# A change to a kernel

A Trainium2 kernel in raw Bass. Each change is traced through the code before it is run; then its result is given, and at the end why.

## The inputs

The reference program's inputs, by name, type and shape:

~~~text
x: float32 [4, 512, 256]
ctx_1024: float32 [4, 512, 256]
g_xattn: float32 [1]
g_ffn: float32 [1]
L0_xattn_Wq: float32 [256, 256]
L0_xattn_bq: float32 [256]
L0_xattn_Wk: float32 [256, 256]
L0_xattn_bk: float32 [256]
L0_xattn_Wv: float32 [256, 256]
L0_xattn_bv: float32 [256]
L0_xattn_Wo: float32 [256, 256]
L0_xattn_bo: float32 [256]
L0_ffn_w_router: float32 [256, 8]
L0_ffn_fc1_w: float32 [8, 256, 512]
L0_ffn_fc2_w: float32 [8, 256, 256]
L0_ffn_gate_w: float32 [256, 512]
L0_ffn_up_w: float32 [256, 512]
L0_ffn_down_w: float32 [512, 256]
~~~

## The kernel

This version passes the check below. Parts that the changes do not touch are left out, as marked.

~~~python
from contextlib import ExitStack
import concourse.bass as bass
from concourse import mybir
P = 128
ALU = mybir.AluOpType
ACT = mybir.ActivationFunctionType
AX = mybir.AxisListType
F32 = mybir.dt.float32
BF16 = mybir.dt.bfloat16
U32 = mybir.dt.uint32
I32 = mybir.dt.int32
def flamingo_layer(nc, x, ctxT, g_xattn, g_ffn, WqT, bq, WkT, bk, WvT, bv, WoT, bo,
                   w_router, fc1_w, fc2_w, gate_w, up_w, down_w, out):
    B, S, D = x.shape
    H = 16
    DK = D // H
    T = B * S
    NT = T // P
    TB = S // P
    DC = D // P
    E = fc1_w.shape[0]
    I2 = fc1_w.shape[2]
    IE = I2 // 2
    ISH = gate_w.shape[1]
    IC = ISH // P
    G = 4
    NG = H // G
    GROUPS = B * NG
    TERMS = 6
    Q_PART = [0, 1, 2, 0, 1, 0]
    K_PART = [0, 0, 0, 1, 1, 2]
    KS = TERMS * DK
    KM = KS + 2
    VW = 2 * DK
    VS = DK + 1
    VROW = (H - 1) * VS + VW
    SLOTS = (2 * T + E * (P - 1)) // P
    UN = 3
    assert SLOTS % UN == 0
    PASSES = SLOTS // UN
    EPS = 1e-5
    q_scr = nc.dram_tensor("q_parts", (B, 3, D, S), BF16, kind="Internal").ap()
    k_scr = nc.dram_tensor("k_parts", (B, 3, D, S), BF16, kind="Internal").ap()
    CAP = T + P
    SPARE = SLOTS - 2 * T // P
    ROWS = E * CAP + SPARE * P
    slot_x = nc.dram_tensor("slot_x", (ROWS, D), F32, kind="Internal").ap()
    slot_y = nc.dram_tensor("slot_y", (SLOTS * P, D), F32, kind="Internal").ap()
    with ExitStack() as stack:
        def sb(name, shape, dt=F32):
            return stack.enter_context(nc.sbuf_tensor(name, shape, dt))
        def sem(name):
            return stack.enter_context(nc.semaphore(name))
        def sems(name, n):
            return [sem(f"{name}{i}") for i in range(n)]
        ident = sb("ident", [P, P])
        before = sb("before", [P, P])
        less = sb("less", [P, 2, P], BF16)
        ones = sb("ones", [P, P])
        W = {n: sb(f"w_{n}", [P, DC, D]) for n in "qkvo"}
# ... lines 61 to 69 left out
        gates = sb("gates", [P, 2])
        tg = sb("tg", [P, 2])
        X = sb("X", [P, NT, D])
        CH = sb("CH", [P, NT, D])
        ZERO = sb("ZERO", [P, D])
        stats = sb("stats", [P, NT, 6])
        mv = sb("mv", [P, NT, 2])
        var_eps = sb("var_eps", [P, NT])
# ... lines 78 to 81 left out
        R3 = sb("R3", [P, 8192])
        R4 = sb("R4", [P, NT * VROW + 1024])
        PS = stack.enter_context(nc.psum_tensor("PS", [P, 8, 512], F32))
        fc1 = R3[:, :].rearrange("p (c e n) -> p c e n", c=DC, e=E)
        XN = R2[:, 0:2048].rearrange("p (s t d) -> p s t d", s=2, t=TB)
        XNT = R2[:, 2048:4096].rearrange("p (s c n) -> p s c n", s=2, c=DC)
        CT = R2[:, 4096:6144].rearrange("p (s c n) -> p s c n", s=2, c=DC)
        QP = R3[:, 5120:8192].bitcast(BF16).rearrange("p (j a n) -> p j a n", j=4, a=3)
        QS = [R1[:, 1024 * g:1024 * (g + 1)].bitcast(BF16).rearrange("p (h n) -> p h n", h=G) for g in range(NG)]
        KST = [R1[:, 4096 + 1024 * g:4096 + 1024 * (g + 1)].bitcast(BF16).rearrange("p (h n) -> p h n", h=G)
               for g in range(NG)]
        PT = R2[:, :].rearrange("p (k h n) -> p k h n", k=TB, h=G)
        VA = R4[:, 0:NT * VROW].rearrange("p (t w) -> p t w", t=NT)
        OT = [R4[:, NT * VROW + 512 * i:NT * VROW + 512 * (i + 1)] for i in range(2)]
# ... lines 96 to 98 left out
        CTT = R2[:, 0:2048].rearrange("p (s c n) -> p s c n", s=2, c=DC)
        AO = R2[:, 2048:4096].rearrange("p (s n) -> p s n", s=4)
        CTT0 = R1[:, 5120:6144].rearrange("p (c n) -> p c n", c=DC)
        AO0 = R1[:, 4096:5120].rearrange("p (s n) -> p s n", s=2)
        H2T = R1[:, 0:4096].rearrange("p (c n) -> p c n", c=DC)
        SG = R2[:, 4096:5120].rearrange("p (s n) -> p s n", s=2)
        HS = R1[:, 4096:8192].rearrange("p (s c n) -> p s c n", s=2, c=IC)
        XG = R4[:, 0:768].rearrange("p (s d) -> p s d", s=UN)
        XGT = R4[:, 768:1536].rearrange("p (s d) -> p s d", s=UN)
        HE = R4[:, 1536:2304].rearrange("p (s d) -> p s d", s=UN)
        HET = R4[:, 2304:3072].rearrange("p (s d) -> p s d", s=UN)
        SE = R2[:, 5120:5888].rearrange("p (s d) -> p s d", s=UN)
        YE = R2[:, 5888:6656].rearrange("p (s d) -> p s d", s=UN)
        NGA = 8
        GA = R3[:, 0:2 * NGA * D].rearrange("p (s k d) -> p s k d", s=NGA, k=2)
        FO = R3[:, 4096:4096 + NGA * D].rearrange("p (s d) -> p s d", s=NGA)
        LG = sb("LG", [P, NT, E])
        mx8 = sb("mx8", [P, NT, 8])
        ix8 = sb("ix8", [P, NT, 8], U32)
        ixf = sb("ixf", [P, NT, 2])
        io8 = sb("io8", [P, E])
        io16 = sb("io16", [P, NT])
        io40 = sb("io40", [P, SLOTS])
        ecap = sb("ecap", [P, E])
        OH = sb("OH", [P, NT, 2, E])
        OHS = sb("OHS", [P, NT, E])
        PRE = sb("PRE", [P, NT + 1, E])
        RK = sb("RK", [P, TB, E])
        PM = sb("PM", [P, NT, 2, E])
        posf = sb("posf", [P, NT, 2])
        pos = sb("pos", [P, NT, 2], U32)
        back = sb("back", [P, NT, 2])
        pos_y = sb("pos_y", [P, NT, 2], U32)
        cnt_gt = sb("cnt_gt", [P, E, NT])
        tl = sb("tl", [P, 4, E])
        shift = sb("shift", [P, 2, E])
        hop = sb("hop", [1, E])
        ge = sb("ge", [1, 2, SLOTS, E])
        eidf = sb("eidf", [1, SLOTS])
        rowf = sb("rowf", [1, SLOTS])
        eid = sb("eid", [1, SLOTS], I32)
        row = sb("row", [1, SLOTS], I32)
        pad = sb("pad", [1, E], I32)
        sc = sb("sc", [P, 4, NT])
        scg = sb("scg", [P, 2, NT])
# ... lines 144 to 165 left out
        h2_ready, h2_t, h2t_ready, lg_done, lg_ready = (sem(n) for n in ("h2_ready", "h2_t", "h2t_ready", "lg_done", "lg_ready"))
        dve_route, chosen, ranked, placed = sem("dve_route"), sem("chosen"), sem("ranked"), sem("placed")
        counted, table_ready, gap_ready, exp_sc = sem("counted"), sem("table_ready"), sem("gap_ready"), sem("exp_sc")
        pos_y_ready = sem("pos_y_ready")
        zero_ready, zero_out, padded, scattered = sem("zero_ready"), sem("zero_out"), sem("padded"), sem("scattered")
        gu_done, silu_ready, hs_ready, down_done, base_ready = (sem(n) for n in ("gu_done", "silu_ready", "hs_ready", "down_done", "base_ready"))
        xg_in = sems("xg_in", UN)
        xg_t, xgt_ready, h1_done, se_ready, he_ready, he1 = (sem(n) for n in ("xg_t", "xgt_ready", "h1_done", "se_ready", "he_ready", "he1"))
        he_t, het_ready, y_done, y_ready = (sem(n) for n in ("he_t", "het_ready", "y_done", "y_ready"))
        y_out = sems("y_out", UN)
        ga_in = sems("ga_in", 2 * NGA)
        fo1, fo_ready = sem("fo1"), sem("fo_ready")
        fo_out = sems("fo_out", NGA)
        block = stack.enter_context(nc.Block())
        def wait(eng, s, n):
            if not isinstance(n, int) or n > 0:
                eng.wait_ge(s, n)
        def over_slots(eng, step):
            for it in range(2):
                for u in range(UN):
                    step(it, u, it == 0, False)
            with eng.Fori(2, PASSES - 1) as it:
                for u in range(UN):
                    step(it, u, False, False)
            for u in range(UN):
                step(PASSES - 1, u, False, True)
        EARLY = 4 * G
        def smax_schedule(i, kt):
            s = 4 * i + 6 + kt
            return s if s < GROUPS * G else None
        OUT_AT = TB + 1
        M2_AT = 2 * TB + 2
        BE = B - 2
        COMBINED = ((0, 1, 2, 2), (2, 2, 2, 0))
        AHEAD = 2
        def qk_bank(b, j):
            return 2 + j if b < B - 1 or j < 2 else j - 2
        def smax_bank(n):
            return 4 + n % 2 if n < EARLY else 3 + n % 3
        def ctt(b, c):
            return CTT[:, b % 2, c, :] if b else CTT0[:, c, :]
        def ctt_bank(b, c):
            return c if b else 4 + c
        def wo_bank(b, h):
            return 2 + h if b else 4 + h
        @block.sync
        def _(sp):
# ... lines 213 to 220 left out
            def store_parts(b):
                for j in range(4):
                    dst = k_scr if j < 2 else q_scr
                    sp.wait_ge(q3_ready, 4 * b + j + 1)
                    sp.dma_start(dst[b, :, (j % 2) * P:(j % 2 + 1) * P, :].rearrange("a p n -> p a n"), QP[:, j, :, :])\
                      .then_inc(qp_out[j], 16)
            def parts_stored(b):
                for j in range(4):
                    sp.wait_ge(qp_out[j], 16 * (b + 1))
# ... lines 230 to 239 left out
            def load_max(i):
                for part, s in ((0, m1_ready), (1, m2_ready)):
                    sp.wait_ge(s, i + 1)
                    sp.dma_start(QS[i % NG][KS + part:KS + part + 1, :, :].rearrange("p h n -> p (h n)"),
                                 mparts[:, i % 2, part, :]).then_inc(m_in[i % 2], 16)
# ... lines 245 to 255 left out
            for i in range(GROUPS):
# ... lines 257 to 270 left out
                        sp.dma_start(fc2[:, c, e, :], fc2_w[e, c * P:(c + 1) * P, :].rearrange("e p n -> p e n"))\
                          .then_inc(w_in["fc2"], 16)
                if i == 2 + E // 2:
                    sp.wait_ge(zero_ready, 1)
                    sp.dma_start(slot_x[E * CAP:ROWS, :].rearrange("(n p) d -> p n d", p=P),
                                 ZERO[:, :].unsqueeze(1).to_broadcast([P, SPARE, D])).then_inc(zero_out, 16)
            pad_row = [sp.alloc_register(f"pad_row_{e}") for e in range(E)]
            load_row = [sp.alloc_register(f"load_row_{u}") for u in range(UN)]
            def rows_at(register, last):
                return bass.ds(sp.snap(register, min_val=0, max_val=last), P)
            sp.wait_ge(table_ready, 3)
            for e in range(E):
                sp.reg_load(pad_row[e], pad[0:1, e:e + 1])
                sp.dma_start(slot_x[rows_at(pad_row[e], E * CAP - P), :], ZERO[:, :]).then_inc(padded, 16)
            for u in range(UN):
                sp.reg_load(load_row[u], row[0:1, u:u + 1])
            sp.wait_ge(zero_out, 16)
            sp.wait_ge(padded, 16 * E)
            sp.wait_ge(scattered, 16 * 2 * NT)
            for u in range(UN):
                sp.dma_start(XG[:, u, :], slot_x[rows_at(load_row[u], ROWS - P), :]).then_inc(xg_in[u], 16)
            def slot_dmas(it, u, first, last):
                j = it * UN + u
                if not last:
                    sp.reg_load(load_row[u], row[0:1, bass.ds(j + UN, 1)])
                    sp.wait_ge(xg_t, j + 1)
                    sp.dma_start(XG[:, u, :], slot_x[rows_at(load_row[u], ROWS - P), :]).then_inc(xg_in[u], 16)
                if not (first and u < 2):
                    store_result(j - 2, (u - 2) % UN)
            def store_result(j, u):
                sp.wait_ge(y_ready, j + 1)
                sp.dma_start(slot_y[bass.ds(j * P, P), :], YE[:, u, :]).then_inc(y_out[u], 16)
            over_slots(sp, slot_dmas)
            for j in (SLOTS - 2, SLOTS - 1):
                store_result(j, j % UN)
            for t in range(NT):
                b, q = divmod(t, TB)
                sp.wait_ge(fo_ready, t + 1)
                sp.dma_start(out[b, q * P:(q + 1) * P, :], FO[:, t % NGA, :]).then_inc(fo_out[t % NGA], 16)
            for n in range(NGA):
                sp.wait_ge(fo_out[n], 16 * (NT // NGA))
        @block.gpsimd
        def _(pool):
            nc.gpsimd.memset(ident[:, :], 0.0).then_inc(const_ready, 1)
            nc.gpsimd.memset(before[:, :], 1.0).then_inc(const_ready, 1)
            nc.gpsimd.memset(ones[:, :], 1.0).then_inc(consts, 1)
            nc.gpsimd.memset(minus_half[:, :], -0.5).then_inc(consts, 1)
            nc.gpsimd.memset(ZERO[:, :], 0.0).then_inc(zero_ready, 1)
            pool.wait_ge(const_ready, 2)
            nc.gpsimd.affine_select(out=ident[:, :], in_=ident[:, :], compare_op=ALU.not_equal, fill=1.0, base=0,
                                    pattern=[[-1, P]], channel_multiplier=1).then_inc(consts, 1)
            nc.gpsimd.affine_select(out=before[:, :], in_=before[:, :], compare_op=ALU.is_gt, fill=0.0, base=0,
                                    pattern=[[1, P]], channel_multiplier=-1).then_inc(consts, 1)
            nc.gpsimd.iota(io8[:, :], [[1, E]], base=0, channel_multiplier=0,
                           allow_small_or_imprecise_dtypes=True).then_inc(consts, 1)
            nc.gpsimd.iota(io16[:, :], [[P, NT]], base=0, channel_multiplier=0,
                           allow_small_or_imprecise_dtypes=True).then_inc(consts, 1)
            nc.gpsimd.iota(io40[:, :], [[1, SLOTS]], base=0, channel_multiplier=0,
                           allow_small_or_imprecise_dtypes=True).then_inc(consts, 1)
            nc.gpsimd.iota(ecap[:, :], [[CAP, E]], base=0, channel_multiplier=0,
                           allow_small_or_imprecise_dtypes=True).then_inc(consts, 1)
            nc.gpsimd.memset(PRE[:, 0, :], 0.0).then_inc(consts, 1)
            nc.gpsimd.memset(VA[:, :, :], 1.0).then_inc(va_ones, 1)
            pool.wait_ge(consts, 3)
            nc.gpsimd.tensor_scalar(less[:, 0, :], ident[:, :], -1.0, None, ALU.mult).then_inc(less_ready, 1)
            nc.gpsimd.tensor_scalar(less[:, 1, :], ident[:, :], -4.0, None, ALU.mult).then_inc(less_ready, 1)
            pool.wait_ge(va_ones, 1)
            for b in range(B):
                pool.wait_ge(ln_ve, b + 1)
                sl = slice(b * TB, (b + 1) * TB)
                nc.gpsimd.tensor_tensor(rstd[:, sl], var_eps[:, sl], minus_half[:, sl], ALU.pow).then_inc(ln_rstd, 1)
            for g in range(NG):
                pool.wait_ge(kones, g) if g else pool.wait_ge(ln_rstd, B)
                nc.gpsimd.memset(KST[g][KS:KM, :, :], 1.0).then_inc(kones, 1)
            pool.wait_ge(kones, NG)
            def rstd_second(b):
                pool.wait_ge(ln_ve, B + b + 1)
                sl = slice(b * TB, (b + 1) * TB)
                nc.gpsimd.tensor_tensor(rstd[:, sl], var_eps[:, sl], minus_half[:, sl], ALU.pow).then_inc(ln_rstd, 1)
            def scatter(b):
                pool.wait_ge(placed, b + 1)
                for t in range(b * TB, (b + 1) * TB):
                    for k in range(2):
                        nc.gpsimd.indirect_dma_start(slot_x, bass.IndirectOffsetOnAxis(ap=pos[:, t, k:k + 1], axis=0),
                                                     CH[:, t, :], None).then_inc(scattered, 16)
            for b in range(B - 1):
                rstd_second(b)
            scatter(0)
            rstd_second(B - 1)
            for b in range(1, B):
                scatter(b)
            pool.wait_ge(pos_y_ready, 1)
            for u in range(UN):
                pool.wait_ge(y_out[u], 16 * (SLOTS // UN))
            for t in range(NT):
                for k in range(2):
                    if t >= NGA:
                        pool.wait_ge(fo_ready, t - NGA + 1)
                    nc.gpsimd.indirect_dma_start(GA[:, t % NGA, k, :], None, slot_y,
                                                 bass.IndirectOffsetOnAxis(ap=pos_y[:, t, k:k + 1], axis=0))\
                        .then_inc(ga_in[2 * (t % NGA) + k], 16)
        @block.scalar
        def _(act):
            act.dma_start(X[:, 0:TB, :], x[0].rearrange("(t p) d -> p t d", p=P)).then_inc(x_in[0], 16)
# ... lines 375 to 383 left out
            def xnt_copy(b):
                if b >= 2:
                    act.wait_ge(qk_done, 4 * (b - 1))
                for c in range(DC):
                    act.wait_ge(xt_done, 2 * b + c + 1)
                    nc.scalar.copy(XNT[:, b % 2, c, :], PS[:, c, :]).then_inc(xnt_ready, 1)
            def bias_of(j):
                return bias_sc[:, 1 - j // 2, j % 2:j % 2 + 1]
            def scale_of(j):
                return 1.0 if j < 2 else 0.25
            def first_part(b, j):
                act.wait_ge(qk_done, 4 * b + j + 1)
                if b:
                    act.wait_ge(qp_out[j], 16 * b)
                nc.scalar.activation(QP[:, j, 0, :], PS[:, qk_bank(b, j), :], ACT.Identity, bias=bias_of(j),
                                     scale=scale_of(j)).then_inc(q1_ready, 1)
            def second_part(b, j):
                act.wait_ge(less1_done, 4 * b + j + 1)
                nc.scalar.activation(QP[:, j, 1, :], PS[:, qk_bank(b, j), :], ACT.Identity, bias=bias_of(j),
                                     scale=scale_of(j)).then_inc(q2_ready, 1)
# ... lines 404 to 419 left out
            def m_first(i):
                act.wait_ge(mt_done, i + 1)
                if i >= 2:
                    act.wait_ge(m_in[i % 2], 32 * (i // 2))
                nc.scalar.copy(mparts[:, i % 2, 0, :], PS[0:G * TB, 7, 0:P]).then_inc(m1_ready, 1)
            def out_copy(i):
                act.wait_ge(pv_done, TB * (i + 1))
                if i >= 2:
                    act.wait_ge(ot_t, i - 1)
                nc.scalar.copy(OT[i % 2], PS[:, 6, :]).then_inc(ot_ready, 1)
# ... lines 430 to 443 left out
            def ctt_first(b):
                act.wait_ge(ct_t, 2 * b + 1)
                if b >= 2:
                    act.wait_ge(wo_done, 2 * (b - 1))
                nc.scalar.copy(CTT[:, b % 2, 0, :], PS[:, 0, :]).then_inc(ctt_ready, 1)
            def h2t_first(b):
                act.wait_ge(h2_t, 2 * b + 1)
                nc.scalar.copy(H2T[:, 0, b * S:(b + 1) * S], PS[:, 4, :]).then_inc(h2t_ready, 1)
            def silu(b, c):
                n = IC * b + c
                act.wait_ge(gu_done, n + 1)
                if n >= 2:
                    act.wait_ge(hs_ready, n - 1)
                nc.scalar.activation(SG[:, n % 2, :], PS[:, 2 * (n % 2), :], ACT.Silu).then_inc(silu_ready, 1)
# ... lines 458 to 475 left out
            def hidden_copy(j, u):
                act.wait_ge(he_t, j + 1)
                nc.scalar.copy(HET[:, u, :], PS[:, 4, 0:IE]).then_inc(het_ready, 1)
# ... lines 479 to 494 left out
        def _(dve):
# ... lines 496 to 504 left out
            def normalise(b, n0, dst, ready):
                dve.wait_ge(ln_rstd, n0 + b + 1)
                for t in range(TB):
                    tt = b * TB + t
                    nc.vector.tensor_scalar(dst(t), X[:, tt, :], mv[:, tt, 0:1], rstd[:, tt:tt + 1],
                                            ALU.subtract, ALU.mult).then_inc(ready, 1)
            def one_max(n):
                s, qt = divmod(n, TB)
                i, j = divmod(s, G)
                dve.wait_ge(smax_done, n + 1)
                if n % 16 == 0 and i >= 2:
                    dve.wait_ge(mt_done, i - 1)
                nc.vector.tensor_reduce(nmax[:, i % 2, j * TB + qt:j * TB + qt + 1], PS[:, smax_bank(n), :], AX.X,
                                        ALU.max, negate=True).then_inc(max_ready, 1)
            early = iter(range(EARLY))
            def early_max(b):
                if b >= 3:
                    n = next(early, None)
                    if n is not None:
                        one_max(n)
            def third_part(b, j):
                dve.wait_ge(less2_done, 4 * b + j + 1)
                nc.vector.tensor_scalar(QP[:, j, 2, :], PS[:, qk_bank(b, j), :], 1.0 if j < 2 else 0.25,
                                        bias_sc[:, 1 - j // 2, j % 2:j % 2 + 1], ALU.mult, ALU.add).then_inc(q3_ready, 1)
# ... lines 529 to 561 left out
            def head_max(s):
                for qt in range(TB):
                    one_max(TB * s + qt)
            def m_second(i):
                dve.wait_ge(m1_ready, i + 1)
                nc.vector.tensor_tensor(mparts[:, i % 2, 1, :], PS[0:G * TB, 7, 0:P], mparts[:, i % 2, 0, :],
                                        ALU.subtract).then_inc(m2_ready, 1)
            def denominators(i):
                dve.wait_ge(ot_t, i + 1)
                if i >= 2:
                    dve.wait_ge(ctx_ready, i - 1)
                o = PS[:, 7, :].rearrange("p (q h w) -> p q h w", q=TB, h=G)
                nc.vector.reciprocal(rden[:, i % 2, :, :], o[:, :, :, DK]).then_inc(rden_ready, 1)
# ... lines 575 to 584 left out
            def ctt_second(b):
                dve.wait_ge(ct_t, 2 * b + 2)
                if b >= 2:
                    dve.wait_ge(wo_done, 2 * (b - 1))
                for c in range(DC) if b == 0 else (1,):
                    nc.vector.tensor_copy(ctt(b, c), PS[:, ctt_bank(b, c), :]).then_inc(ctt_ready, 1)
            def ao(n):
                return AO[:, n % 4, :] if n >= 2 else AO0[:, n, :]
# ... lines 593 to 606 left out
            def statistics(b):
                dve.wait_ge(x1_ready, 2 * b + 2)
                layernorm(b, B)
# ... lines 610 to 633 left out
            def h2t_second(b):
                dve.wait_ge(h2_t, 2 * b + 2)
                nc.vector.tensor_copy(H2T[:, 1, b * S:(b + 1) * S], PS[:, 5, :]).then_inc(h2t_ready, 1)
            def logits(b):
                dve.wait_ge(lg_done, b + 1)
                nc.vector.tensor_copy(LG[:, b * TB:(b + 1) * TB, :],
                                      PS[:, 6, 0:TB * E].rearrange("p (t e) -> p t e", t=TB)).then_inc(lg_ready, 1)
            def hidden(b, c):
                n = IC * b + c
                dve.wait_ge(silu_ready, n + 1)
                if b >= 2:
                    dve.wait_ge(down_done, 2 * (b - 1))
                nc.vector.tensor_tensor(HS[:, b % 2, c, :], SG[:, n % 2, :], PS[:, 2 * (n % 2) + 1, :], ALU.mult)\
                    .then_inc(hs_ready, 1)
            def shared_out(b, h):
                dve.wait_ge(down_done, 2 * b + h + 1)
                tt = slice(b * TB + 2 * h, b * TB + 2 * h + 2)
                nc.vector.scalar_tensor_tensor(out=X[:, tt, :], in0=PS[:, 6 + h, :].rearrange("p (t d) -> p t d", t=2),
                                               scalar=tg[:, 1:2], in1=X[:, tt, :], op0=ALU.mult, op1=ALU.add)\
                    .then_inc(base_ready, 1)
            chain = [0]
            def step(ins):
                chain[0] += 1
                ins.then_inc(dve_route, 1)
                dve.wait_ge(dve_route, chain[0])
            def many(instructions):
                for ins in instructions:
                    chain[0] += 1
                    ins.then_inc(dve_route, 1)
                dve.wait_ge(dve_route, chain[0])
            def choose(b):
                tiles = range(b * TB, (b + 1) * TB)
                sl = slice(b * TB, (b + 1) * TB)
                dve.wait_ge(lg_ready, b + 1)
                many(nc.vector.max(mx8[:, t, :], LG[:, t, :]) for t in tiles)
                many(nc.vector.max_index(ix8[:, t, :], mx8[:, t, :], LG[:, t, :]) for t in tiles)
                step(nc.vector.tensor_copy(ixf[:, sl, :], ix8[:, sl, 0:2]))
                step(nc.vector.tensor_tensor(OH[:, sl, :, :], io8[:, :].unsqueeze(1).unsqueeze(1).to_broadcast([P, TB, 2, E]),
                                             ixf[:, sl, :].unsqueeze(3).to_broadcast([P, TB, 2, E]), ALU.is_equal))
                step(nc.vector.tensor_tensor(OHS[:, sl, :], OH[:, sl, 0, :], OH[:, sl, 1, :], ALU.add))
                for t in tiles:
                    ins = nc.vector.tensor_tensor(PRE[:, t + 1, :], PRE[:, t, :], OHS[:, t, :], ALU.add)
                    if t == tiles[-1]:
                        ins.then_inc(chosen, 1)
                        dve.wait_ge(chosen, b + 1)
                    else:
                        step(ins)
            def place(b):
                sl = slice(b * TB, (b + 1) * TB)
                dve.wait_ge(ranked, b + 1)
                step(nc.vector.tensor_tensor(RK[:, :, :], PS[:, 7, b * TB * E:(b + 1) * TB * E].rearrange("p (t e) -> p t e", t=TB),
                                             ecap[:, :].unsqueeze(1).to_broadcast([P, TB, E]), ALU.add))
                step(nc.vector.tensor_tensor(PM[:, sl, :, :], OH[:, sl, :, :],
                                             RK[:, :, :].unsqueeze(2).to_broadcast([P, TB, 2, E]), ALU.mult))
                step(nc.vector.tensor_reduce(posf[:, sl, :], PM[:, sl, :, :], AX.X, ALU.add))
                nc.vector.tensor_copy(pos[:, sl, :], posf[:, sl, :]).then_inc(placed, 1)
                dve.wait_ge(placed, b + 1)
            def tabulate():
                dve.wait_ge(counted, 1)
                total = PS[:, 7, NT * E:(NT + 1) * E]
                step(nc.vector.tensor_tensor(cnt_gt[:, :, :], total.unsqueeze(2).to_broadcast([P, E, NT]),
                                             io16[:, :].unsqueeze(1).to_broadcast([P, E, NT]), ALU.is_gt))
                nc.vector.tensor_tensor(pad[:, :], PS[0:1, 7, NT * E:(NT + 1) * E], ecap[0:1, :], ALU.add).then_inc(table_ready, 1)
                step(nc.vector.tensor_reduce(tl[:, 0, :], cnt_gt[:, :, :], AX.X, ALU.add))
                src = 0
                for n, d in enumerate((1, 2, 4)):
                    to = n + 1
                    many([nc.vector.tensor_copy(tl[:, to, 0:d], tl[:, src, 0:d]),
                          nc.vector.tensor_tensor(tl[:, to, d:E], tl[:, src, d:E], tl[:, src, 0:E - d], ALU.add)])
                    src = to
                many([nc.vector.tensor_scalar(hop[:, :], tl[0:1, 0, :], -float(P), float(CAP), ALU.mult, ALU.add),
                      nc.vector.tensor_tensor(ge[:, 0, :, :], io40[0:1, :].unsqueeze(2).to_broadcast([1, SLOTS, E]),
                                              tl[0:1, 3, :].unsqueeze(1).to_broadcast([1, SLOTS, E]), ALU.is_ge)])
                many([nc.vector.tensor_tensor(ge[:, 1, :, :], ge[:, 0, :, :],
                                              hop[:, :].unsqueeze(1).to_broadcast([1, SLOTS, E]), ALU.mult),
                      nc.vector.tensor_reduce(eidf[:, :], ge[:, 0, :, :], AX.X, ALU.add)])
                step(nc.vector.tensor_reduce(rowf[:, :], ge[:, 1, :, :], AX.X, ALU.add))
                nc.vector.scalar_tensor_tensor(out=row[:, :], in0=io40[0:1, :], scalar=float(P), in1=rowf[:, :],
                                               op0=ALU.mult, op1=ALU.add).then_inc(table_ready, 1)
                nc.vector.tensor_scalar(eid[:, :], eidf[:, :], float(E - 1), None, ALU.min).then_inc(table_ready, 1)
            def place_results():
                step(nc.vector.tensor_tensor(shift[:, 0, :], tl[:, 3, :], tl[:, 0, :], ALU.subtract))
                step(nc.vector.scalar_tensor_tensor(out=shift[:, 1, :], in0=shift[:, 0, :], scalar=float(P), in1=ecap[:, :],
                                                    op0=ALU.mult, op1=ALU.subtract))
                step(nc.vector.tensor_tensor(PM[:, :, :, :].rearrange("p t k e -> p (t k) e"), OH[:, :, :, :].rearrange("p t k e -> p (t k) e"),
                                             shift[:, 1, :].unsqueeze(1).to_broadcast([P, 2 * NT, E]), ALU.mult))
                step(nc.vector.tensor_reduce(back[:, :, :], PM[:, :, :, :], AX.X, ALU.add))
                nc.vector.tensor_tensor(pos_y[:, :, :], posf[:, :, :], back[:, :, :], ALU.add).then_inc(pos_y_ready, 1)
            dve.wait_ge(consts, 9)
            for b in range(B):
                if b:
# ... lines 725 to 729 left out
                    statistics(b)
                if b:
                    logits(b - 1)
                normalise(b, B, lambda t: CH[:, b * TB + t, :], h2_ready)
                if b:
                    choose(b - 1)
                if b >= 2:
# ... lines 737 to 743 left out
            choose(B - 1)
            nc.vector.tensor_tensor(sc[:, 0, :], mx8[:, :, 1], mx8[:, :, 0], ALU.subtract).then_inc(gap_ready, 1)
            for c in range(AHEAD + 1, IC):
                hidden(0, c)
            place(B - 1)
            tabulate()
            hidden(1, 0)
            place_results()
            for h in range(2):
                shared_out(0, h)
            for b in range(1, BE):
# ... lines 755 to 763 left out
            step(nc.vector.tensor_scalar(scg[:, 1, :], sc[:, 0, :], tg[:, 1:2], None, ALU.mult))
            def slot_result(it, u):
                dve.wait_ge(y_done, it * UN + u + 1)
                wait(dve, y_out[u], it * 16)
                nc.vector.tensor_copy(YE[:, u, :], PS[:, 5 + u, 0:D]).then_inc(y_ready, 1)
            def slot_products(it, u, first, last):
                j = it * UN + u
                dve.wait_ge(se_ready, j + 1)
                wait(dve, he_t, j - UN + 1)
                nc.vector.tensor_tensor(HE[:, u, :], SE[:, u, :], PS[:, 1 + u, IE:I2], ALU.mult).then_inc(he_ready, 1)
                if u == UN - 1:
                    slot_result(it, 0)
                elif not first:
                    slot_result(it - 1, u + 1)
            over_slots(dve, slot_products)
            for u in (1, 2):
                slot_result(PASSES - 1, u)
            def combine(t):
                n = t % NGA
                dve.wait_ge(ga_in[2 * n], 16 * (t // NGA + 1))
                dve.wait_ge(ga_in[2 * n + 1], 16 * (t // NGA + 1))
                dve.wait_ge(base_ready, 2 * (t // TB + 1))
                nc.vector.scalar_tensor_tensor(out=X[:, t, :], in0=GA[:, n, 0, :], scalar=scg[:, 0, t:t + 1],
                                               in1=X[:, t, :], op0=ALU.mult, op1=ALU.add).then_inc(fo1, 1)
                dve.wait_ge(fo1, t + 1)
                if t >= NGA:
                    dve.wait_ge(fo_out[n], 16 * (t // NGA))
                nc.vector.scalar_tensor_tensor(out=FO[:, n, :], in0=GA[:, n, 1, :], scalar=scg[:, 1, t:t + 1],
                                               in1=X[:, t, :], op0=ALU.mult, op1=ALU.add).then_inc(fo_ready, 1)
            done = iter(range(NT))
            for b, tiles_after in zip(range(BE, B), COMBINED):
                for c in range(IC):
                    hidden(b, c)
                    if c == 0 and b > BE:
                        for h in range(2):
                            shared_out(b - 1, h)
                    for _ in range(tiles_after[c]):
                        combine(next(done))
            for h in range(2):
                shared_out(B - 1, h)
            for t in done:
                combine(t)
        @block.tensor
        def _(pe):
            mm = nc.tensor.matmul
# ... lines 809 to 832 left out
            def early_scores(b):
                if b >= 3:
                    n = next(early, None)
                    if n is not None:
                        scores_for_max(n)
            def less_first(b, j):
                pe.wait_ge(q1_ready, 4 * b + j + 1)
                mm(PS[:, qk_bank(b, j), :], less[:, j // 2, :], QP[:, j, 0, :], start=False, stop=True, skip_group_check=True).then_inc(less1_done, 1)
            def less_second(b, j):
                pe.wait_ge(q2_ready, 4 * b + j + 1)
                mm(PS[:, qk_bank(b, j), :], less[:, j // 2, :], QP[:, j, 1, :], start=False, stop=True, skip_group_check=True).then_inc(less2_done, 1)
# ... lines 844 to 887 left out
            def max_transpose(i):
                pe.wait_ge(max_ready, TB * G * (i + 1))
                if i == 0:
                    pe.wait_ge(va_ready, TB * B)
                if i >= 2:
                    pe.wait_ge(ctx_ready, i - 1)
                nc.tensor.transpose(PS[0:G * TB, 7, 0:P], nmax[:, i % 2, :], ident[:, :]).then_inc(mt_done, 1)
# ... lines 895 to 905 left out
            def out_transpose(i):
                pe.wait_ge(ot_ready, i + 1)
                pe.wait_ge(m2_ready, min(i + 2, GROUPS))
                wait(pe, ctx_ready, i)
                for qt in range(TB):
                    last = nc.tensor.transpose(PS[:, 7, qt * P:(qt + 1) * P], OT[i % 2][:, qt * P:(qt + 1) * P], ident[:, :])
                last.then_inc(ot_t, 1)
# ... lines 913 to 945 left out
                def scores(kt, j):
                    n = G * (TB * i + kt) + j
                    if n >= 3:
                        pe.wait_ge(exp_done, n - 2)
                    mm(PS[:, n % 3, :], KST[g][0:KM, j, kt * P:(kt + 1) * P], QS[g][0:KM, j, :],
                       start=True, stop=True).then_inc(st_done, 1)
# ... lines 952 to 1030 left out
            def count():
                pe.wait_ge(placed, B)
                mm(PS[:, 7, NT * E:(NT + 1) * E], ones[:, :], PRE[:, NT, :], start=True, stop=True).then_inc(counted, 1)
# ... lines 1034 to 1069 left out
            def expert_of(register):
                return bass.ds(pe.snap(register, min_val=0, max_val=E - 1), 1)
            def transpose_rows(it, u):
                pe.wait_ge(xg_in[u], (it + 1) * 16)
                wait(pe, xgt_ready, it * UN + u)
                for c in range(DC):
                    last = nc.tensor.transpose(PS[:, 0, c * P:(c + 1) * P], XG[:, u, c * P:(c + 1) * P], ident[:, :])
                last.then_inc(xg_t, 1)
            def transpose_hidden(j, u):
                pe.wait_ge(he_ready, j + 1)
                wait(pe, het_ready, j)
                for c in range(IE // P):
                    last = nc.tensor.transpose(PS[:, 4, c * P:(c + 1) * P], HE[:, u, c * P:(c + 1) * P], ident[:, :])
                last.then_inc(he_t, 1)
# ... lines 1084 to 1129 left out
_INS = ['x', 'ctx_1024T', 'g_xattn', 'g_ffn', 'WqT', 'bq', 'WkT', 'bk', 'WvT', 'bv', 'WoT', 'bo',
        'w_router', 'fc1_w', 'fc2_w', 'gate_w', 'up_w', 'down_w']
def kernel(**inputs):
# ... lines 1133 to 1136 left out
    B, S, D = a['x'].shape
# ... lines 1138 to 1148 left out
    for name, v in zip(_INS, laid):
        v = _np.ascontiguousarray(v)
        arrays[f"in_{name}_dram"] = v
        args.append(nc.dram_tensor(f"in_{name}_dram", v.shape, mybir.dt.from_np(v.dtype), kind="ExternalInput").ap())
    args.append(nc.dram_tensor("out_dram", (B, S, D), F32, kind="ExternalOutput").ap())
# ... lines 1154 to 1157 left out
~~~

## The check

Each version is built for the chip and then run in the instruction-level simulator with its race detector on. The run must end, and the outputs must be finite and agree with the reference within bounds. A version can fail by a data race, a semaphore race, a deadlock, NaN or inf, wrong values, a read of memory that it has not written, or a refusal by the build. The simulator fills memory that was never written with NaN and refuses most reads of bytes that still belong to an earlier tile.

## Change 1, to the kernel above

~~~diff
--- before.py
+++ after.py
@@ -44,8 +44,9 @@
     CAP = T + P
     SPARE = SLOTS - 2 * T // P
     ROWS = E * CAP + SPARE * P
-    slot_x = nc.dram_tensor("slot_x", (ROWS, D), F32, kind="Internal").ap()
-    slot_y = nc.dram_tensor("slot_y", (SLOTS * P, D), F32, kind="Internal").ap()
+    DT = D + 2
+    slot_x = nc.dram_tensor("slot_x", (ROWS, DT), F32, kind="Internal").ap()
+    token_y = nc.dram_tensor("token_y", (2 * T + SLOTS * P, D), F32, kind="Internal").ap()
     with ExitStack() as stack:
         def sb(name, shape, dt=F32):
             return stack.enter_context(nc.sbuf_tensor(name, shape, dt))
@@ -70,8 +71,8 @@
         gates = sb("gates", [P, 2])
         tg = sb("tg", [P, 2])
         X = sb("X", [P, NT, D])
-        CH = sb("CH", [P, NT, D])
-        ZERO = sb("ZERO", [P, D])
+        CH = sb("CH", [P, NT, DT])
+        ZERO = sb("ZERO", [P, DT])
         stats = sb("stats", [P, NT, 6])
         mv = sb("mv", [P, NT, 2])
         var_eps = sb("var_eps", [P, NT])
@@ -103,15 +104,13 @@
         H2T = R1[:, 0:4096].rearrange("p (c n) -> p c n", c=DC)
         SG = R2[:, 4096:5120].rearrange("p (s n) -> p s n", s=2)
         HS = R1[:, 4096:8192].rearrange("p (s c n) -> p s c n", s=2, c=IC)
-        XG = R4[:, 0:768].rearrange("p (s d) -> p s d", s=UN)
+        XG = R4[:, 3072:3072 + UN * DT].rearrange("p (s d) -> p s d", s=UN)
         XGT = R4[:, 768:1536].rearrange("p (s d) -> p s d", s=UN)
         HE = R4[:, 1536:2304].rearrange("p (s d) -> p s d", s=UN)
         HET = R4[:, 2304:3072].rearrange("p (s d) -> p s d", s=UN)
         SE = R2[:, 5120:5888].rearrange("p (s d) -> p s d", s=UN)
         YE = R2[:, 5888:6656].rearrange("p (s d) -> p s d", s=UN)
-        NGA = 8
-        GA = R3[:, 0:2 * NGA * D].rearrange("p (s k d) -> p s k d", s=NGA, k=2)
-        FO = R3[:, 4096:4096 + NGA * D].rearrange("p (s d) -> p s d", s=NGA)
+        GA = R3[:, :].rearrange("p (t k d) -> p t k d", t=NT, k=2)
         LG = sb("LG", [P, NT, E])
         mx8 = sb("mx8", [P, NT, 8])
         ix8 = sb("ix8", [P, NT, 8], U32)
@@ -127,14 +126,14 @@
         PM = sb("PM", [P, NT, 2, E])
         posf = sb("posf", [P, NT, 2])
         pos = sb("pos", [P, NT, 2], U32)
-        back = sb("back", [P, NT, 2])
-        pos_y = sb("pos_y", [P, NT, 2], U32)
+        spill = sb("spill", [P, SLOTS])
+        destf = sb("destf", [P, SLOTS])
+        dest = sb("dest", [P, SLOTS], U32)
         cnt_gt = sb("cnt_gt", [P, E, NT])
         tl = sb("tl", [P, 4, E])
-        shift = sb("shift", [P, 2, E])
         hop = sb("hop", [1, E])
-        ge = sb("ge", [1, 2, SLOTS, E])
-        eidf = sb("eidf", [1, SLOTS])
+        ge = sb("ge", [P, 2, SLOTS, E])
+        eidf = sb("eidf", [P, SLOTS])
         rowf = sb("rowf", [1, SLOTS])
         eid = sb("eid", [1, SLOTS], I32)
         row = sb("row", [1, SLOTS], I32)
@@ -166,16 +165,15 @@
         h2_ready, h2_t, h2t_ready, lg_done, lg_ready = (sem(n) for n in ("h2_ready", "h2_t", "h2t_ready", "lg_done", "lg_ready"))
         dve_route, chosen, ranked, placed = sem("dve_route"), sem("chosen"), sem("ranked"), sem("placed")
         counted, table_ready, gap_ready, exp_sc = sem("counted"), sem("table_ready"), sem("gap_ready"), sem("exp_sc")
-        pos_y_ready = sem("pos_y_ready")
+        tokens_in, token_of, dest_ready, combined = (sem(n) for n in ("tokens_in", "token_of", "dest_ready", "combined"))
         zero_ready, zero_out, padded, scattered = sem("zero_ready"), sem("zero_out"), sem("padded"), sem("scattered")
         gu_done, silu_ready, hs_ready, down_done, base_ready = (sem(n) for n in ("gu_done", "silu_ready", "hs_ready", "down_done", "base_ready"))
         xg_in = sems("xg_in", UN)
         xg_t, xgt_ready, h1_done, se_ready, he_ready, he1 = (sem(n) for n in ("xg_t", "xgt_ready", "h1_done", "se_ready", "he_ready", "he1"))
         he_t, het_ready, y_done, y_ready = (sem(n) for n in ("he_t", "het_ready", "y_done", "y_ready"))
         y_out = sems("y_out", UN)
-        ga_in = sems("ga_in", 2 * NGA)
-        fo1, fo_ready = sem("fo1"), sem("fo_ready")
-        fo_out = sems("fo_out", NGA)
+        ga_in = sems("ga_in", B)
+        tile_ready, out_done = sem("tile_ready"), sem("out_done")
         block = stack.enter_context(nc.Block())
         def wait(eng, s, n):
             if not isinstance(n, int) or n > 0:
@@ -195,8 +193,8 @@
             return s if s < GROUPS * G else None
         OUT_AT = TB + 1
         M2_AT = 2 * TB + 2
-        BE = B - 2
-        COMBINED = ((0, 1, 2, 2), (2, 2, 2, 0))
+        BE = B - 1
+        COMBINED = (0, 2, 3, 0)
         AHEAD = 2
         def qk_bank(b, j):
             return 2 + j if b < B - 1 or j < 2 else j - 2
@@ -271,9 +269,9 @@
                         sp.dma_start(fc2[:, c, e, :], fc2_w[e, c * P:(c + 1) * P, :].rearrange("e p n -> p e n"))\
                           .then_inc(w_in["fc2"], 16)
                 if i == 2 + E // 2:
-                    sp.wait_ge(zero_ready, 1)
+                    sp.wait_ge(zero_ready, 3)
                     sp.dma_start(slot_x[E * CAP:ROWS, :].rearrange("(n p) d -> p n d", p=P),
-                                 ZERO[:, :].unsqueeze(1).to_broadcast([P, SPARE, D])).then_inc(zero_out, 16)
+                                 ZERO[:, :].unsqueeze(1).to_broadcast([P, SPARE, DT])).then_inc(zero_out, 16)
             pad_row = [sp.alloc_register(f"pad_row_{e}") for e in range(E)]
             load_row = [sp.alloc_register(f"load_row_{u}") for u in range(UN)]
             def rows_at(register, last):
@@ -294,28 +292,37 @@
                 if not last:
                     sp.reg_load(load_row[u], row[0:1, bass.ds(j + UN, 1)])
                     sp.wait_ge(xg_t, j + 1)
+                    sp.wait_ge(dest_ready, j + 1)
                     sp.dma_start(XG[:, u, :], slot_x[rows_at(load_row[u], ROWS - P), :]).then_inc(xg_in[u], 16)
-                if not (first and u < 2):
-                    store_result(j - 2, (u - 2) % UN)
-            def store_result(j, u):
-                sp.wait_ge(y_ready, j + 1)
-                sp.dma_start(slot_y[bass.ds(j * P, P), :], YE[:, u, :]).then_inc(y_out[u], 16)
             over_slots(sp, slot_dmas)
-            for j in (SLOTS - 2, SLOTS - 1):
-                store_result(j, j % UN)
-            for t in range(NT):
-                b, q = divmod(t, TB)
-                sp.wait_ge(fo_ready, t + 1)
-                sp.dma_start(out[b, q * P:(q + 1) * P, :], FO[:, t % NGA, :]).then_inc(fo_out[t % NGA], 16)
-            for n in range(NGA):
-                sp.wait_ge(fo_out[n], 16 * (NT // NGA))
+            for u in range(UN):
+                sp.wait_ge(y_out[u], 16 * (SLOTS // UN))
+            for b in range(B):
+                sp.dma_start(GA[:, b * TB:(b + 1) * TB, :, :].rearrange("p t k d -> p t (k d)"),
+                             token_y[2 * b * S:2 * (b + 1) * S, :].rearrange("(t p k) d -> p t (k d)", p=P, k=2))\
+                  .then_inc(ga_in[b], 16)
+            for n in range(NT // 2):
+                b, h = divmod(n, 2)
+                if b < BE:
+                    sp.wait_ge(tile_ready, 2 * n + 2)
+                else:
+                    sp.wait_ge(base_ready, n + 1)
+                sp.dma_start(out[b, 2 * h * P:2 * (h + 1) * P, :].rearrange("(t p) d -> p t d", p=P),
+                             X[:, 2 * n:2 * n + 2, :]).then_inc(out_done, 16)
+            sp.wait_ge(out_done, 16 * (NT // 2))
         @block.gpsimd
         def _(pool):
             nc.gpsimd.memset(ident[:, :], 0.0).then_inc(const_ready, 1)
             nc.gpsimd.memset(before[:, :], 1.0).then_inc(const_ready, 1)
             nc.gpsimd.memset(ones[:, :], 1.0).then_inc(consts, 1)
             nc.gpsimd.memset(minus_half[:, :], -0.5).then_inc(consts, 1)
-            nc.gpsimd.memset(ZERO[:, :], 0.0).then_inc(zero_ready, 1)
+            nc.gpsimd.memset(ZERO[:, 0:D], 0.0).then_inc(zero_ready, 1)
+            nc.gpsimd.memset(ZERO[:, D:D + 1], 4.0 * T).then_inc(zero_ready, 1)
+            nc.gpsimd.memset(ZERO[:, D + 1:DT], -1.0).then_inc(zero_ready, 1)
+            nc.gpsimd.iota(spill[:, :], [[P, SLOTS]], base=2 * T, channel_multiplier=1,
+                           allow_small_or_imprecise_dtypes=True).then_inc(tokens_in, 1)
+            nc.gpsimd.iota(CH[:, :, D], [[2 * P, NT]], base=0, channel_multiplier=2,
+                           allow_small_or_imprecise_dtypes=True).then_inc(tokens_in, 1)
             pool.wait_ge(const_ready, 2)
             nc.gpsimd.affine_select(out=ident[:, :], in_=ident[:, :], compare_op=ALU.not_equal, fill=1.0, base=0,
                                     pattern=[[-1, P]], channel_multiplier=1).then_inc(consts, 1)
@@ -348,6 +355,7 @@
                 sl = slice(b * TB, (b + 1) * TB)
                 nc.gpsimd.tensor_tensor(rstd[:, sl], var_eps[:, sl], minus_half[:, sl], ALU.pow).then_inc(ln_rstd, 1)
             def scatter(b):
+                pool.wait_ge(tokens_in, 2)
                 pool.wait_ge(placed, b + 1)
                 for t in range(b * TB, (b + 1) * TB):
                     for k in range(2):
@@ -359,16 +367,11 @@
             rstd_second(B - 1)
             for b in range(1, B):
                 scatter(b)
-            pool.wait_ge(pos_y_ready, 1)
-            for u in range(UN):
-                pool.wait_ge(y_out[u], 16 * (SLOTS // UN))
-            for t in range(NT):
-                for k in range(2):
-                    if t >= NGA:
-                        pool.wait_ge(fo_ready, t - NGA + 1)
-                    nc.gpsimd.indirect_dma_start(GA[:, t % NGA, k, :], None, slot_y,
-                                                 bass.IndirectOffsetOnAxis(ap=pos_y[:, t, k:k + 1], axis=0))\
-                        .then_inc(ga_in[2 * (t % NGA) + k], 16)
+            for j in range(SLOTS):
+                pool.wait_ge(dest_ready, j + 1)
+                pool.wait_ge(y_ready, j + 1)
+                nc.gpsimd.indirect_dma_start(token_y, bass.IndirectOffsetOnAxis(ap=dest[:, j:j + 1], axis=0),
+                                             YE[:, j % UN, :], None).then_inc(y_out[j % UN], 16)
         @block.scalar
         def _(act):
             act.dma_start(X[:, 0:TB, :], x[0].rearrange("(t p) d -> p t d", p=P)).then_inc(x_in[0], 16)
@@ -668,6 +671,7 @@
                 many(nc.vector.max(mx8[:, t, :], LG[:, t, :]) for t in tiles)
                 many(nc.vector.max_index(ix8[:, t, :], mx8[:, t, :], LG[:, t, :]) for t in tiles)
                 step(nc.vector.tensor_copy(ixf[:, sl, :], ix8[:, sl, 0:2]))
+                step(nc.vector.tensor_copy(CH[:, sl, D + 1], ixf[:, sl, 0]))
                 step(nc.vector.tensor_tensor(OH[:, sl, :, :], io8[:, :].unsqueeze(1).unsqueeze(1).to_broadcast([P, TB, 2, E]),
                                              ixf[:, sl, :].unsqueeze(3).to_broadcast([P, TB, 2, E]), ALU.is_equal))
                 step(nc.vector.tensor_tensor(OHS[:, sl, :], OH[:, sl, 0, :], OH[:, sl, 1, :], ALU.add))
@@ -702,23 +706,15 @@
                           nc.vector.tensor_tensor(tl[:, to, d:E], tl[:, src, d:E], tl[:, src, 0:E - d], ALU.add)])
                     src = to
                 many([nc.vector.tensor_scalar(hop[:, :], tl[0:1, 0, :], -float(P), float(CAP), ALU.mult, ALU.add),
-                      nc.vector.tensor_tensor(ge[:, 0, :, :], io40[0:1, :].unsqueeze(2).to_broadcast([1, SLOTS, E]),
-                                              tl[0:1, 3, :].unsqueeze(1).to_broadcast([1, SLOTS, E]), ALU.is_ge)])
-                many([nc.vector.tensor_tensor(ge[:, 1, :, :], ge[:, 0, :, :],
+                      nc.vector.tensor_tensor(ge[:, 0, :, :], io40[:, :].unsqueeze(2).to_broadcast([P, SLOTS, E]),
+                                              tl[:, 3, :].unsqueeze(1).to_broadcast([P, SLOTS, E]), ALU.is_ge)])
+                many([nc.vector.tensor_tensor(ge[0:1, 1, :, :], ge[0:1, 0, :, :],
                                               hop[:, :].unsqueeze(1).to_broadcast([1, SLOTS, E]), ALU.mult),
                       nc.vector.tensor_reduce(eidf[:, :], ge[:, 0, :, :], AX.X, ALU.add)])
-                step(nc.vector.tensor_reduce(rowf[:, :], ge[:, 1, :, :], AX.X, ALU.add))
+                step(nc.vector.tensor_reduce(rowf[:, :], ge[0:1, 1, :, :], AX.X, ALU.add))
                 nc.vector.scalar_tensor_tensor(out=row[:, :], in0=io40[0:1, :], scalar=float(P), in1=rowf[:, :],
                                                op0=ALU.mult, op1=ALU.add).then_inc(table_ready, 1)
-                nc.vector.tensor_scalar(eid[:, :], eidf[:, :], float(E - 1), None, ALU.min).then_inc(table_ready, 1)
-            def place_results():
-                step(nc.vector.tensor_tensor(shift[:, 0, :], tl[:, 3, :], tl[:, 0, :], ALU.subtract))
-                step(nc.vector.scalar_tensor_tensor(out=shift[:, 1, :], in0=shift[:, 0, :], scalar=float(P), in1=ecap[:, :],
-                                                    op0=ALU.mult, op1=ALU.subtract))
-                step(nc.vector.tensor_tensor(PM[:, :, :, :].rearrange("p t k e -> p (t k) e"), OH[:, :, :, :].rearrange("p t k e -> p (t k) e"),
-                                             shift[:, 1, :].unsqueeze(1).to_broadcast([P, 2 * NT, E]), ALU.mult))
-                step(nc.vector.tensor_reduce(back[:, :, :], PM[:, :, :, :], AX.X, ALU.add))
-                nc.vector.tensor_tensor(pos_y[:, :, :], posf[:, :, :], back[:, :, :], ALU.add).then_inc(pos_y_ready, 1)
+                nc.vector.tensor_scalar(eid[:, :], eidf[0:1, :], float(E - 1), None, ALU.min).then_inc(table_ready, 1)
             dve.wait_ge(consts, 9)
             for b in range(B):
                 if b:
@@ -730,7 +726,7 @@
                     statistics(b)
                 if b:
                     logits(b - 1)
-                normalise(b, B, lambda t: CH[:, b * TB + t, :], h2_ready)
+                normalise(b, B, lambda t: CH[:, b * TB + t, 0:D], h2_ready)
                 if b:
                     choose(b - 1)
                 if b >= 2:
@@ -748,7 +744,6 @@
             place(B - 1)
             tabulate()
             hidden(1, 0)
-            place_results()
             for h in range(2):
                 shared_out(0, h)
             for b in range(1, BE):
@@ -766,43 +761,46 @@
                 dve.wait_ge(y_done, it * UN + u + 1)
                 wait(dve, y_out[u], it * 16)
                 nc.vector.tensor_copy(YE[:, u, :], PS[:, 5 + u, 0:D]).then_inc(y_ready, 1)
-            def slot_products(it, u, first, last):
-                j = it * UN + u
+            def destination(j):
+                u = j % UN
+                dve.wait_ge(xg_in[u], 16 * (j // UN + 1))
+                nc.vector.scalar_tensor_tensor(out=destf[:, j:j + 1], in0=XG[:, u, D + 1:DT], scalar=eidf[:, j:j + 1],
+                                               in1=XG[:, u, D:D + 1], op0=ALU.not_equal, op1=ALU.add).then_inc(token_of, 1)
+                dve.wait_ge(token_of, j + 1)
+                nc.vector.tensor_tensor(dest[:, j:j + 1], destf[:, j:j + 1], spill[:, j:j + 1], ALU.min).then_inc(dest_ready, 1)
+            dve.wait_ge(tokens_in, 2)
+            destination(0)
+            for j in range(SLOTS):
+                it, u = divmod(j, UN)
                 dve.wait_ge(se_ready, j + 1)
                 wait(dve, he_t, j - UN + 1)
                 nc.vector.tensor_tensor(HE[:, u, :], SE[:, u, :], PS[:, 1 + u, IE:I2], ALU.mult).then_inc(he_ready, 1)
+                if j + 1 < SLOTS:
+                    destination(j + 1)
                 if u == UN - 1:
                     slot_result(it, 0)
-                elif not first:
+                elif it:
                     slot_result(it - 1, u + 1)
-            over_slots(dve, slot_products)
             for u in (1, 2):
                 slot_result(PASSES - 1, u)
             def combine(t):
-                n = t % NGA
-                dve.wait_ge(ga_in[2 * n], 16 * (t // NGA + 1))
-                dve.wait_ge(ga_in[2 * n + 1], 16 * (t // NGA + 1))
-                dve.wait_ge(base_ready, 2 * (t // TB + 1))
-                nc.vector.scalar_tensor_tensor(out=X[:, t, :], in0=GA[:, n, 0, :], scalar=scg[:, 0, t:t + 1],
-                                               in1=X[:, t, :], op0=ALU.mult, op1=ALU.add).then_inc(fo1, 1)
-                dve.wait_ge(fo1, t + 1)
-                if t >= NGA:
-                    dve.wait_ge(fo_out[n], 16 * (t // NGA))
-                nc.vector.scalar_tensor_tensor(out=FO[:, n, :], in0=GA[:, n, 1, :], scalar=scg[:, 1, t:t + 1],
-                                               in1=X[:, t, :], op0=ALU.mult, op1=ALU.add).then_inc(fo_ready, 1)
-            done = iter(range(NT))
-            for b, tiles_after in zip(range(BE, B), COMBINED):
-                for c in range(IC):
-                    hidden(b, c)
-                    if c == 0 and b > BE:
-                        for h in range(2):
-                            shared_out(b - 1, h)
-                    for _ in range(tiles_after[c]):
-                        combine(next(done))
+                dve.wait_ge(ga_in[t // TB], 16)
+                nc.vector.scalar_tensor_tensor(out=X[:, t, :], in0=GA[:, t, 0, :], scalar=scg[:, 0, t:t + 1],
+                                               in1=X[:, t, :], op0=ALU.mult, op1=ALU.add).then_inc(combined, 1)
+                dve.wait_ge(combined, t + 1)
+                nc.vector.scalar_tensor_tensor(out=X[:, t, :], in0=GA[:, t, 1, :], scalar=scg[:, 1, t:t + 1],
+                                               in1=X[:, t, :], op0=ALU.mult, op1=ALU.add).then_inc(tile_ready, 1)
+            tiles = iter(range(NT))
+            def combine_next(count):
+                for _ in range(count):
+                    combine(next(tiles))
+            for c in range(IC):
+                hidden(BE, c)
+                combine_next(COMBINED[c])
+            combine_next(NT - sum(COMBINED))
+            dve.wait_ge(tile_ready, NT)
             for h in range(2):
-                shared_out(B - 1, h)
-            for t in done:
-                combine(t)
+                shared_out(BE, h)
         @block.tensor
         def _(pe):
             mm = nc.tensor.matmul
~~~

### Trace

1. The diff, hunk by hunk.
 - `slot_x` rows widen to `DT = D + 2`, and `slot_y` becomes `token_y` with `2*T + SLOTS*P` rows.
 - `CH` and `ZERO` are widened.
 - `XG` moves to R4 from 3072. `GA` takes all of R3, and `FO` and `NGA` go.
 - `spill`, `destf` and `dest` are added, `ge` and `eidf` get P partitions, and `back`, `pos_y` and `shift` go.
 - Semaphores `tokens_in`, `token_of`, `dest_ready`, `combined`, `tile_ready`, `out_done` and `ga_in` per batch are added.
 - `BE = B - 1`, and `COMBINED` is flat.
 - SP waits on `dest_ready`, then loads GA and stores from X.
 - Pool fills the ZERO and CH columns and scatters YE to `token_y`.
 - DVE copies the first choice into CH, tabulates on all partitions, unrolls its slot loop with `destination`, and combines into X.

2. Sizes. XG was 768 = 3·D, so D = 256, DC = 2 and DT = 258. R3 holds 8192 = NT·2·256, so NT = 16, T = 2048, and with TB = 4 (S = 512, one bank) B = 4. `fc1` gives 2·E·I2 = 8192. `RK`, `mx8` and the shifts 1, 2, 4 fit E = 8, I2 = 512. SLOTS = (4096 + 8·127)//128 = 39 and PASSES = 13. Growth per partition is a few hundred bytes, since a one-partition tensor already reserves its bytes on all partitions. The total cannot be formed from what is printed.

3. Does XG overlap a live view? It spans 3072 to 3846. HET ends at 3072, and OT starts at 16·287 = 4592. VA tiles 10 to 13 lie under it. The first load follows `sp.wait_ge(scattered, 16 * 2 * NT)`, which follows `placed` for the last batch and so the attention reads. The printed views are clear. Lines 96 to 98 are left out.

4. Who writes the two new columns? `iota(CH[:, :, D], [[2 * P, NT]], ... channel_multiplier=2)` gives 256t + 2p, twice the token number. `step(nc.vector.tensor_copy(CH[:, sl, D + 1], ixf[:, sl, 0]))` puts the first expert there. Scatter waits `tokens_in` 2 and `placed`, which comes after that step. ZERO's three memsets are covered by `zero_ready` 3 before the first DMA that reads it, and the pad DMAs follow on SP. Nothing is read unwritten.

5. Tabulation. `total` is a product with `ones`, so every partition holds it; `tl` and `io40` are full height. `ge[0:1, 1]` uses `hop` on partition 0 only, and `rowf` and `eid` keep one row. Each dependence has a `many` or `step` between. `table_ready` still gets 3 increments.

6. `destination(j)`: `(XG[D+1] != eid) + XG[D]`, then a minimum with `spill`. A real token gives 2·token + 0 for the first choice and + 1 for the second, at most 4095, below every spill value (base 4096). Rows 0 to 4095 are each named once. That matches the load `"(t p k) d -> p t (k d)"`, row 256t + 2p + k. Operands are fp32 SBUF columns from partition 0; the output is U32, as `pos` already was.

7. Waits around the slots. At j = 0 DVE has done destination(0), then HE 0, then destination(1). SP loads slot 3 after `xg_t` 1 and `dest_ready` 1. At j = 20, destination(21) needs slot 21's load, which needs `dest_ready` 19; that came earlier. At j = 38 no destination remains. XG is rewritten only after both readers, because `token_of` precedes `dest_ready`. Each `xg_in[u]` value is waited by both PE and DVE before the next load. PE's `slot_matmuls` is left out, but no printed wait forms a cycle.

8. YE. The first `slot_result` comes at j = 2 for slot 0, at j = 3 for slot 1, and so on; slots 37 and 38 follow the loop, so `y_ready` counts slots in order. DVE waits `y_out[u]` at 16·it before rewriting YE[u]. SP's final 16·13 per u covers all 39 scatters before GA is loaded over fc1.

9. Combine. The old `base_ready` wait is gone. X of batches 0 to 2 was written by earlier shared_out calls on DVE. The Trainium skill warns that a DVE read after write needs a semaphore or an intervening op. Here 39 rounds of `dve.wait_ge(token_of, j + 1)` on later DVE instructions lie between, in a strict FIFO. Batch 3 is closed by `dve.wait_ge(tile_ready, NT)` before its shared_out. Lines 755 to 763 are left out, so placing batch 2's shared_out rests on the loop over `range(1, BE)`.

10. Output. `tile_ready` 2n + 2 for n = 0 to 5 releases X tiles after their second add. `base_ready` 7 and 8 release batch 3; there are 8 increments in all. `out_done` is waited only at its full total of 128.

11. Where do padding rows go? They carry 4T = 8192 and −1. The comparison adds 1, so destf = 8193. Spill is 4096 + 128j + p. For j = 0 the minimum is 4096 + p, unique. For j = 31 it is 8064 + p, at most 8191, still unique. For j = 32, spill is 8192 + p: partition 0 gets 8192, and every padding partition from 1 on gets 8193. From j = 33, spill starts at 8320, so every padding row gets 8193. The constant 4T is smaller than the last spill value, 9087. The row lies inside the 9088 rows, so there is no out-of-bounds access.

12. Are there such slots? Full tiles need 32 slots, and eight experts with ragged ends need roughly four more. An unused slot has eidf = 8 and reads the zeroed tail of `slot_x`, so all 128 partitions are padding. With about 36 used, slots 36, 37 and 38 all write row 8193 in every partition; ragged ends among slots 33 to 35 can add to it.

13. Are those writes ordered? Pool issues slot 37 after `dest_ready` 38 and `y_ready` 38. The copy for slot 37 waits `y_out[1]`, which covers slot 34, not slot 36. Slot 36's increment on `y_out[0]` is waited only by SP at the end. The Trainium skill's page on DMA says two DMAs on one queue are not ordered in their writes, and that an index repeated within one DMA has no ordering either. So scatters 36, 37 and 38 write one DRAM row with nothing between them. No one reads row 8193, so values stay right; the conflict is purely write against write.

14. Would it be met? The passing kernel leaves its 32 scatters into `slot_x` unordered with each other and with the pad DMAs, all on distinct rows. So indirect writes are not taken as covering the whole tensor; whether the repeated row is compared is not shown.

15. Weighing. Numbers, waits and ranges otherwise close. The one fault found is that spill stops being the minimum from slot 32 on, so unordered scatters share row 8193 of `token_y`. The forecast is a data race in DRAM. A pass remains possible if scattered rows are not compared, since that row is never read.

Verdict before the run: it fails with a data race (chance of passing: 45 in 100).

### Result

The version failed with a data race.

~~~text
RaceCondition: Single-core race (core 0)
WRITE(token_y) without proper synchronization with prior op WRITE(token_y) that updates y_out1 to 192, but this WRITE only waited on y_out1 >= 176. Both are SDMA packets (numbered per (queue, engine) ring, over the whole run, in the order their producers registered them): prior is packets on SWDGE queue 0 (qPoolDynamic) engines 4,5,6,7,8,9,10,11,12,13,14,15 (#66 on engine 0); current is packets on SWDGE queue 0 (qPoolDynamic) engines 0,1,2,3,4,5,6,7,8,9,10,11,12,13,14,15 (#67 on engine 0): the two DMAs spray these bytes over their engines differently (or the simulator does not know which engin [cut]
Prior Instruction I-964 :  PL DMACopy out=[dt.float32@token_y_set:[[256, 9088], [1, 256]]] in=[dt.float32@R2_set+6144:[[8192, 128], [1, 256]], dt.uint32@dest_set+34:[[39, 128], [1, 1]], R[Pool_last_index_962]] queue=qPoolDynamic mode=Copy oob_is_err=True cce_op=AluOpType.bypass single_packet=False ant_dge_precooked=False  update:S[y_out1]+=16
Current Instruction I-969 :  PL DMACopy out=[dt.float32@token_y_set:[[256, 9088], [1, 256]]] in=[dt.float32@R2_set+6400:[[8192, 128], [1, 256]], dt.uint32@dest_set+35:[[39, 128], [1, 1]], R[Pool_last_index_967]] queue=qPoolDynamic mode=Copy oob_is_err=True cce_op=AluOpType.bypass single_packet=False ant_dge_precooked=False  update:S[y_out2]+=16
~~~

## Trying a fix

Steps 11 to 13 found it. `dest_set+34` and `dest_set+35` are slots 34 and 35: padding reaches row 8193 from both, and the later scatter waited 176, not slot 34's 192, on `y_out1`. The sentinel must reach at least the last spill row, 9087, so no row repeats.

~~~diff
--- before.py
+++ after.py
@@ -318,5 +318,5 @@
             nc.gpsimd.memset(minus_half[:, :], -0.5).then_inc(consts, 1)
             nc.gpsimd.memset(ZERO[:, 0:D], 0.0).then_inc(zero_ready, 1)
-            nc.gpsimd.memset(ZERO[:, D:D + 1], 4.0 * T).then_inc(zero_ready, 1)
+            nc.gpsimd.memset(ZERO[:, D:D + 1], float(2 * T + SLOTS * P)).then_inc(zero_ready, 1)
             nc.gpsimd.memset(ZERO[:, D + 1:DT], -1.0).then_inc(zero_ready, 1)
             nc.gpsimd.iota(spill[:, :], [[P, SLOTS]], base=2 * T, channel_multiplier=1,
~~~

Padding now gives `destf` 9088 + 1 = 9089, above every spill value, so the minimum is always 4096 + 128j + p: one row per slot and partition, within the 9088 rows. Real tokens stay at most 4095, and fp32 holds all these integers exactly. No wait, size or count changes. What remains is a fault later in the run, in the combine or the last shared batch, whose tensor-engine side is partly left out; the printed waits there close. Chance of passing: 88 in 100.

The patched version passed the check.

The run confirms that a larger sentinel in `ZERO` cures the fault; the patched version was not run on a chip. It adds no wait and gives up no overlap or part of the change. `ZERO` is the only printed source of that value, so nothing else needs mending. "The sentinel must reach at least the last spill row, 9087" is one too strict: the comparison adds 1, so 9086 would do.

## Why change 1 failed

What decides is that two writes of the same DRAM bytes need an order even if nobody reads them; the Trainium skill's page on DMA says that two DMAs on one queue do not order their writes. Before the change, `slot_y[bass.ds(j * P, P), :]` gave every slot its own rows.

On a chip the outputs would likely be unharmed (not run): the GA loads read only rows 0 to 4095.

The trace in hindsight. The forecast was right. Step 11 decided it, with steps 12 and 13 adding the unordered scatters. Step 12 gave slots 36 to 38 from an estimate, "With about 36 used", and allowed that ragged ends in 33 to 35 could add; the message names 34 and 35. The result settles the doubt in step 14: scatters that hit one row are compared, although nothing reads it. Steps 3, 7 and 9 rested partly on left-out lines, and the patched version shows no check failure there. No second fault was named or met.

To carry over. When a scatter sends padding rows to spill rows through a minimum with a sentinel, compare the value that a padding row brings to that minimum, which is the sentinel and whatever is added to it, with the largest spill value at the last slot, not only with the first; if it is smaller, rows can repeat, within one DMA and across DMAs that nothing orders.
